# A change to a kernel

A Trainium2 kernel in raw Bass. Each change is traced through the code before it is run; then its result is given, and at the end why.

## The inputs

From the reference program:

~~~python
kernel_name = 'mk_seq_postln_d2_jaxref_r8_9cd775'
~~~

The reference program's inputs, by name, type and shape:

~~~text
L0_attn_x: float32 [1, 2048, 128]
L0_attn_Q_w: float32 [16, 128, 64]
L0_attn_Q_b: float32 [16, 64]
L0_attn_K_w: float32 [16, 128, 64]
L0_attn_K_b: float32 [16, 64]
L0_attn_V_w: float32 [16, 128, 64]
L0_attn_V_b: float32 [16, 64]
L0_attn_O_w: float32 [16, 64, 128]
L0_attn_O_b: float32 [128]
L0_ffn_w1_w: float32 [512, 128]
L0_ffn_w1_s: float32 [512]
L0_ffn_w2_w: float32 [512, 128]
L0_ffn_w2_s: float32 [512]
L0_ffn_h1_w: float32 [512, 512]
L0_ffn_h1_s: float32 [512]
L0_ffn_h2_w: float32 [512, 512]
L0_ffn_h2_s: float32 [512]
L0_ffn_w3_w: float32 [128, 512]
L0_ffn_w3_s: float32 [128]
L1_attn_wq: float32 [128, 128]
L1_attn_bq: float32 [128]
L1_attn_wk: float32 [128, 128]
L1_attn_bk: float32 [128]
L1_attn_wv: float32 [128, 128]
L1_attn_bv: float32 [128]
L1_attn_wo: float32 [128, 128]
L1_attn_bo: float32 [128]
L1_attn_wfq: float32 [128, 128]
L1_attn_bfq: float32 [128]
L1_attn_wfg: float32 [128, 128]
L1_attn_bfg: float32 [128]
L1_attn_up: float32 [16, 1, 8]
L1_attn_uz: float32 [16, 1, 8]
L1_ffn_W: float32 [128, 128]
L1_ffn_b: float32 [128]
L1_ffn_lora_down: float32 [4, 100]
L1_ffn_lora_up: float32 [50, 4]
L1_ffn_down_aux: float32 [100, 128]
L1_ffn_up_aux: float32 [128, 50]
~~~

## The kernel

This version passes the check below. Parts that the changes do not touch are left out, as marked.

~~~python
import math
from contextlib import ExitStack
import numpy as np
import concourse.bass as bass
from concourse import mybir
F32 = mybir.dt.float32
F16 = mybir.dt.float16
BF16 = mybir.dt.bfloat16
I32 = mybir.dt.int32
ALU = mybir.AluOpType
ACT = mybir.ActivationFunctionType
AX = mybir.AxisListType
P = 128
S = 2048
DM = 128
NT = S // P
QC = 512
# ... lines 18 to 27 left out
def build(nc, a, out):
# ... lines 29 to 32 left out
    xt = persist.enter_context(nc.sbuf_tensor("xt", [P, S], F32))
    yt = persist.enter_context(nc.sbuf_tensor("yt", [P, S], F32))
    ident = persist.enter_context(nc.sbuf_tensor("ident", [P, P], F32))
# ... lines 36 to 45 left out
    with ExitStack() as ctx:
        def sb(name, shape, dt=F32):
            return ctx.enter_context(nc.sbuf_tensor(name, shape, dt))
        def psum(name, shape, dt=F32):
            return ctx.enter_context(nc.psum_tensor(name, shape, dt))
        def sem(name):
            return ctx.enter_context(nc.semaphore(name))
# ... lines 53 to 95 left out
        ps_e = psum("ps_e", [P, 2, 2, QC])
# ... lines 97 to 169 left out
        def width(b):
# ... lines 171 to 282 left out
        def _(pool):
            pool.memset(ident[:, :], 0.0).then_inc(s_cst, 1)
            pool.memset(ahead[:, :], 0.0).then_inc(s_cst, 1)
            pool.wait_ge(s_cst, 2)
            pool.affine_select(out=ident[:, :], in_=ident[:, :], compare_op=ALU.not_equal, fill=1.0,
# ... lines 288 to 298 left out
            pool.tensor_copy(ident16[:, :], ident[:, :]).then_inc(s_id, 1)
            for g in range(4):
# ... lines 301 to 303 left out
                pool.tensor_copy(x_part[:, g, 0, :], xt[:, g * QC:(g + 1) * QC]).then_inc(s_hx, 1)
                pool.wait_ge(s_hx, g + 1)
                pool.tensor_tensor(x_part[:, g, 1, :], xt[:, g * QC:(g + 1) * QC], x_part[:, g, 0, :], ALU.subtract).then_inc(s_xs, 1)
# ... lines 307 to 382 left out
        def _(act):
# ... lines 384 to 386 left out
            for g in (1, 3):
                act.wait_ge(s_xt, g + 1)
                act.activation(xt[:, g * QC:(g + 1) * QC], x_bank(g), ACT.Copy).then_inc(s_xtc[g], 1)
            act.wait_ge(s_ld0["k"], 32)
            act.wait_ge(s_ld0["q"], 32)
            for i in range(8):
                n, c = "kq"[i % 2], i // 2
                act.wait_ge(s_pj, i + 1)
                act.activation(hi[n][:, 0, c * QC:(c + 1) * QC], ps_e[:, i % 4 // 2, i % 2], ACT.Identity,
                               bias=(bk if n == "k" else bq)[:, 0:1]).then_inc(s_pjh, 1)
            for g in range(4):
                act.wait_ge(s_pj, 9 + g)
                act.activation(v[:, 0, 4 * g:4 * g + 4, :].rearrange("p t d -> p (t d)"), ps_e[:, g // 2, g % 2], ACT.Copy)\
                    .then_inc(s_pjv, 1)
            def exps(turn):
# ... lines 402 to 409 left out
                act.activation(probs[:, turn % RING, :, o:], ps_e[:, turn % 2, :, o:], ACT.Exp, scale=1.0 / math.sqrt(D0))\
# ... lines 411 to 437 left out
            def empty(op):
# ... lines 439 to 447 left out
                elif kind == "v":
# ... lines 449 to 454 left out
                elif kind == "wt":
# ... lines 456 to 473 left out
        def _(pe):
            def proj(out, p, i):
                n, c = "kq"[i % 2], i // 2
                if p == 0:
# ... lines 478 to 480 left out
                    return pe.matmul(out, w, xt[:, c * QC:(c + 1) * QC], start=True, stop=True)
# ... lines 482 to 490 left out
            def values(out, p, g):
# ... lines 492 to 495 left out
                for t in range(4):
                    tokens = slice(t * P, (t + 1) * P)
                    if p == 0:
                        mm = pe.matmul(out[:, tokens], xt[:, (4 * g + t) * P:(4 * g + t + 1) * P],
# ... lines 500 to 505 left out
            def max_products(b):
                u, t, c = BLOCKS[b]
                p, qc = divmod(u, NQ)
                w = width(b)
# ... lines 510 to 518 left out
            def use_y(op):
# ... lines 520 to 524 left out
                if kind == "mt":
                    pe.wait_ge(s_rm, i + 1)
                    last = pe.transpose(ps_y[0:16, 0:P], rowmax[:, :, :, :].rearrange("p h r t -> p (h r t)"), ident[:, :])
                elif kind == "qk":
                    last = proj(ps_y[:, :], *divmod(i, 8))
                elif kind == "v":
                    last = values(ps_y, *divmod(i, 4))
                elif kind == "wt":
# ... lines 533 to 539 left out
                elif kind == "bound":
# ... lines 541 to 546 left out
                elif kind == "sum":
# ... lines 548 to 553 left out
                elif i + 1 == NU:
# ... lines 555 to 564 left out
            def scores(turn, xs):
# ... lines 566 to 570 left out
                out = ps_e[:, turn % 2]
# ... lines 572 to 591 left out
            def maxima(turn, first):
                u, kt = TURNS[turn]
                o = off(u % NQ, kt)
                for h in range(2):
                    row = 64 * h + 32 * first
                    mm = pe.matmul(ps_e[:, turn % 2, h, o:], negone[row:row + 2, :], mrow[row:row + 2, u % 4, o:],
# ... lines 598 to 617 left out
            def x_features(g):
                pe.wait_ge(s_ldx[g], 16)
                for t in range(4):
                    tr = pe.transpose(x_bank(g)[:, t * P:(t + 1) * P], x_sb[:, 4 * g + t, :], ident[:, :])
                tr.then_inc(s_xt, 1)
            def first_proj(i):
# ... lines 624 to 627 left out
                proj(ps_e[:, i % 4 // 2, i % 2], 0, i).then_inc(s_pj, 1)
            def first_values(g):
                pe.wait_ge(s_pjl, 5 + g)
                values(ps_e[:, g // 2, g % 2], 0, g).then_inc(s_pj, 1)
# ... lines 632 to 676 left out
        def _(dve):
            for g in (0, 2):
                dve.wait_ge(s_xt, g + 1)
                dve.tensor_copy(xt[:, g * QC:(g + 1) * QC], x_bank(g)).then_inc(s_xtc[g], 1)
# ... lines 681 to 683 left out
            def first_low(i):
# ... lines 685 to 687 left out
                dve.scalar_tensor_tensor(lo[n][:, 0, cols], ps_e[:, i % 4 // 2, i % 2], (bk if n == "k" else bq)[:, 0:1],
                                         hi[n][:, 0, cols], ALU.add, ALU.subtract).then_inc(s_pjl, 1)
            def take_max(n, b):
                u, t, c = BLOCKS[b]
                dve.wait_ge(s_xp, n + 1)
                w = width(b)
# ... lines 694 to 710 left out
            def empty(op):
# ... lines 712 to 720 left out
                elif kind == "qk":
# ... lines 722 to 727 left out
                elif kind == "bound":
                    dve.wait_ge(s_yp, n + 1)
                    dve.reduce_sum(total[:, :], ps_y[:, 0:6 * NH].rearrange("p (r o) -> p r o", o=NH), AX.X).then_inc(s_yf, 1)
                elif kind == "sum":
# ... lines 732 to 735 left out
                elif kind == "yo":
# ... lines 737 to 755 left out
            def first_sums():
# ... lines 757 to 761 left out
                dve.tensor_scalar(yt[:, :], xt[:, :], obias[:, 0:1], None, ALU.add).then_inc(s_yi, 1)
            def mask_scores(turn):
                u, kt = TURNS[turn]
                if MASKED[turn]:
# ... lines 766 to 768 left out
                    x = ps_e[:, turn % 2, :, o:o + w]
# ... lines 770 to 787 left out
    NC = 4
    KB = S // NC
# ... lines 790 to 801 left out
    gd = nc.dram_tensor("w_rows", (R_M - R_W1, NC, NQ, H1, QC), BF16, kind="Internal").ap()
# ... lines 803 to 840 left out
    with ExitStack() as ctx:
        def sb(name, shape, dt=F32):
            return ctx.enter_context(nc.sbuf_tensor(name, shape, dt))
        def psum(name, shape, dt=F32):
            return ctx.enter_context(nc.psum_tensor(name, shape, dt))
        def sem(name):
            return ctx.enter_context(nc.semaphore(name))
# ... lines 848 to 882 left out
        uu = sb("uu", [P, NC, JB])
        f1 = sb("f1", [P, NC, JB])
        f0 = sb("f0", [P, NC, JB])
        gparts = {n: sb(f"parts_{n}", [P, 3, m, JB], BF16) for n, m in (("a", 1), ("w1", NC), ("w0", NC))}
# ... lines 887 to 1017 left out
        def _(pool):
# ... lines 1019 to 1027 left out
            def features_low(c):
                pool.wait_ge(s_tf, T_AT["n0", c] + 2)
                pool.wait_ge(s_xh, c + 1)
                pool.tensor_tensor(x_part[:, 1, :], xt[:, CHUNK[c]], x_part[:, 0, :], ALU.subtract).then_inc(s_xl, 1)
# ... lines 1032 to 1050 left out
            pool.tensor_copy(identb[:, :], ident[:, :])
# ... lines 1052 to 1066 left out
        def _(pe):
            def to_tokens(norm, c):
# ... lines 1069 to 1073 left out
                for t in range(4):
                    tr = pe.transpose(ps_t[:, t * P:(t + 1) * P], yt[:, (4 * c + t) * P:(4 * c + t + 1) * P], ident[:, :])
                tr.then_inc(s_tp, 1)
            def to_features(norm, c):
                pe.wait_ge(s_tf, T_AT[norm, c] + 1)
                for t in range(4):
                    tr = pe.transpose(ps_t[:, t * P:(t + 1) * P], xn[:, t, :] if norm == "n0" else x1t[:, 4 * c + t, :], ident[:, :])
# ... lines 1081 to 1137 left out
            def project(kind, c):
# ... lines 1139 to 1142 left out
                elif kind == "f":
# ... lines 1144 to 1149 left out
                if kind == "v":
                    for t in range(4):
                        mm = pe.matmul(out[:, t * P:(t + 1) * P], xt[:, (4 * c + t) * P:(4 * c + t + 1) * P],
                                       w1["wv"][:, :], start=True, stop=True)
                elif kind == "f":
                    mm = pe.matmul(out[:, :], w1["wfq"][:, :], mq[:, c % 2], start=True, stop=True)
                else:
                    mm = pe.matmul(out[:, :], w1["wq" if kind == "q" else "wk"][:, :], xt[:, CHUNK[c]], start=True, stop=True)
                mm.then_inc(s_jp, 1)
            def keep_busy(bank, times):
                for _ in range(times):
                    pe.matmul(bank[:, :], ident[:, :], xt[:, CHUNK[0]], start=True, stop=True)
# ... lines 1162 to 1194 left out
            keep_busy(ps_g[0], 1)
            to_tokens("n1", c)
            keep_busy(ps_g[0], 4)
# ... lines 1198 to 1216 left out
            keep_busy(ps_t, 15)
        @block.scalar
        def _(act):
# ... lines 1220 to 1222 left out
            def features_out(norm, c):
# ... lines 1224 to 1228 left out
                act.activation(xt[:, CHUNK[c]], ps_t[:, :], ACT.Copy).then_inc(s_tf, 1)
# ... lines 1230 to 1235 left out
            def gelu(c, k, o):
# ... lines 1237 to 1245 left out
                elif n == 0:
# ... lines 1247 to 1251 left out
            def projected(kind, c):
# ... lines 1253 to 1257 left out
                elif kind == "k":
# ... lines 1259 to 1311 left out
        def _(dve):
# ... lines 1313 to 1352 left out
            def residual(c):
                m = U_W[c, NH]
                dve.wait_ge(s_u, m + 1)
                dve.scalar_tensor_tensor(yt[:, CHUNK[c]], ps_u[m % 2][:, :], sc["w3"][:, 0:1], xt[:, CHUNK[c]],
# ... lines 1357 to 1447 left out
            for c in range(NC):
# ... lines 1449 to 1451 left out
            dve.scalar_tensor_tensor(f1[:, :, :], uu[:, :, :], -2.0, na[:, :, :].to_broadcast([P, NC, JB]), ALU.mult, ALU.mult)\
# ... lines 1453 to 1464 left out
    with ExitStack() as ctx:
        def sb(name, shape, dt):
            return ctx.enter_context(nc.sbuf_tensor(name, shape, dt))
        def psum(name, shape, dt=F32):
            return ctx.enter_context(nc.psum_tensor(name, shape, dt))
        def sem(name):
            return ctx.enter_context(nc.semaphore(name))
# ... lines 1472 to 1474 left out
        BU = HG * 4 * NC
# ... lines 1476 to 1502 left out
        ps_e = psum("ps_e1", [P, 2, 2, QC])
# ... lines 1504 to 1518 left out
        s_lp = sem("s_lp")
        s_lc = sem("s_lc")
# ... lines 1521 to 1531 left out
        STEPS = (("ct", 0), ("ct", 1), ("wo", 0), ("wo", 1), ("xt", 0), ("xt", 1), ("ct", 2), ("ff", 0), ("wo", 2),
                 ("ff", 1), ("xt", 2), ("ff", 2), ("ct", 3), ("wo", 3), ("xt", 3), ("ff", 3))
        PE_SLOT = {(0, 1): ("wo", 0), (0, 3): ("wo", 1), (2, 1): ("xt", 0), (2, 3): ("xt", 1), (3, 1): ("ct", 2),
                   (3, 3): ("ff", 0), (4, 1): ("wo", 2), (4, 3): ("ff", 1), (6, 1): ("xt", 2), (7, 1): ("ff", 2)}
# ... lines 1536 to 1570 left out
        DIFF = {b: n for n, b in enumerate([b for b in range(2 * NC, BU + LEAD) if b % 2 == 0] +
                                           [b for b in range(BU + LEAD, NU * BU) if b % (2 * NC) == 0])}
# ... lines 1573 to 1669 left out
        def _(act):
            def exps(e):
# ... lines 1672 to 1675 left out
                act.activation(probs[:, HG * (turn % 2) + hh], ps_e[:, e % 2], ACT.Exp).then_inc(s_ex, 1)
# ... lines 1677 to 1682 left out
            def copy_step(kind, c):
                k, m = STEP[kind, c]
                act.wait_ge(s_bp[k], m + 1)
                act.activation(ct[:, c % 2] if kind == "ct" else xt[:, c * QC:(c + 1) * QC], ps_r[:, k, :],
# ... lines 1687 to 1694 left out
            def weights_out(step):
                if step == 0:
                    for n, (dst, rows, cols) in enumerate(((w_t, P, DM), (ua_t, UD, P), (lu_t, RANK, UD), (ld_t, DD, RANK))):
                        act.wait_ge(s_lp, n + 1)
                        act.activation(dst[:, :], ps_e[0:rows, n // 2, n % 2, 0:cols], ACT.Copy).then_inc(s_lc, 1)
# ... lines 1700 to 1703 left out
                act.activation(dst[:, :], ps_e[0:rows, n // 2, n % 2, P:2 * P], ACT.Copy).then_inc(s_lc, 1)
# ... lines 1705 to 1723 left out
            copy_step("xt", 3)
        @block.tensor
        def _(pe):
            def max_block(out, b):
                u, n = divmod(b, BU)
                (hh, t), k = divmod(n // NC, 4), n % NC
# ... lines 1730 to 1733 left out
                if b in DIFF:
                    if b == 2 * NC:
                        pe.wait_ge(s_z, 16 * 2 * (64 - R_M))
                    if b == 2 * NC or b % (NQ * BU) == 0:
# ... lines 1738 to 1744 left out
            def ring(op):
# ... lines 1746 to 1750 left out
                elif kind == "mt":
                    pe.wait_ge(s_mhl, i + 1)
                    last = pe.transpose(ps_r[:, k, :].bitcast(BF16)[0:16 * HG, 0:P],
                                        maxhl[:, :, :, :].rearrange("p r c n -> p (r c n)"), identb[:, :])
                else:
                    pe.wait_ge(s_oc, i + 1)
                    for t in range(4):
                        last = pe.transpose(ps_r[:, k, t * P:(t + 1) * P], pv_raw[:, i % 2, t * P:(t + 1) * P], ident[:, :])
                last.then_inc(s_bp[k], 1)
            def scores(turn, hh):
                u, at = divmod(turn, TU)
                e = HG * turn + hh
                if at == 0 and hh == 0:
                    pe.wait_ge(s_mrd[u % 2], 32 * (u // 2 + 1))
                if e >= 2:
                    pe.wait_ge(s_ex, e - 1)
                for j in range(2):
                    mm = pe.matmul(ps_e[:, e % 2, j], krows[64 * j:64 * j + R_END, u // NQ % 2, hh, at * P:(at + 1) * P],
                                   qrows[64 * j:64 * j + R_END, u % 3, at * P // KB, hh, :], start=True, stop=True)
                mm.then_inc(s_st, 1)
            def pv(turn, j, first, last):
                u, at = divmod(turn, TU)
                pe.wait_ge(s_ex, HG * turn + HG)
                if at == 0 and j == 0 and u > 0:
                    pe.wait_ge(s_oc, u)
                for hh in range(HG):
                    mm = pe.matmul(ps_o[32 * hh:32 * hh + D1 + 1, first:last], v1[:, TU * j + at, HG * (u // NQ) + hh, :],
                                   probs[:, HG * (turn % 2) + hh, j, first:last], start=at == 0 and j == 0,
                                   stop=at == TU - 1 and j == 1, skip_group_check=True)
                if last == QC:
                    mm.then_inc(s_pv, 1)
            def pv_part(turn, hh):
                if turn < 0:
                    return
                if turn % TU == 0:
                    if hh == 1:
                        pv(turn, 0, 0, QC)
                    elif hh > 1:
                        pv(turn, 1, QC // 2 * (hh - 2), QC // 2 * (hh - 1))
                else:
                    pv(turn, hh // 2, QC // 2 * (hh % 2), QC // 2 * (hh % 2 + 1))
            def weight_step(n):
                if n == 0:
                    pe.wait_ge(s_ew, 128)
                    for i, (name, rows, cols) in enumerate((("w", P, DM), ("ua", P, UD), ("lu", UD, RANK), ("ld", RANK, DD))):
                        pe.transpose(ps_e[0:cols, i // 2, i % 2, 0:rows], end_w[name][:, :], ident[0:rows, 0:rows])\
                            .then_inc(s_lp, 1)
                    return
                pe.wait_ge(s_lc, 3 + n)
                lhs, rhs = ((ld_t, end_w["da"]), (lu_t, inner), (outer, ua_t))[n - 1]
                rows = (RANK, UD, P)[n - 1]
                pe.matmul(ps_e[0:rows, (n - 1) // 2, (n - 1) % 2, P:2 * P], lhs[:, :], rhs[:, :], start=True, stop=True)\
                    .then_inc(s_lp, 1)
            def copied(kind, c):
                k, m = STEP[kind, c]
                pe.wait_ge(s_bf[k], m + 1)
            def step(kind, c):
                bank, index = STEP[kind, c]
                out = ps_r[:, bank, :]
                pe.wait_ge(s_bf[bank], index)
                if kind == "ct":
                    k, m = RING_AT["fin", NU - NQ + c]
                    pe.wait_ge(s_bf[k], m + 1)
                elif kind == "wo":
                    copied("ct", c)
                elif kind == "ff":
                    copied("xt", c)
                    if c == 0:
                        pe.wait_ge(s_wt, 1)
                for t in range(4):
                    tile = out[:, t * P:(t + 1) * P]
                    if kind == "ct":
                        mm = pe.transpose(tile, ctxt[:, 4 * c + t, :], ident[:, :])
                    elif kind == "wo":
                        mm = pe.matmul(tile, ct[:, c % 2, t * P:(t + 1) * P], end_w["wo"][:, :], start=True, stop=True)
                    elif kind == "xt":
                        pe.wait_ge(s_nx, 4 * c + t + 1)
                        mm = pe.transpose(tile, x_sb[:, 4 * c + t, :], ident[:, :])
                    else:
                        mm = pe.matmul(tile, xt[:, (4 * c + t) * P:(4 * c + t + 1) * P], w_t[:, :], start=True, stop=True)
# ... lines 1831 to 1838 stand in the diff
            pe.wait_ge(s_cv, 1)
            for turn, ops in enumerate(TURNS):
                rest = list(ops)
                for hh in range(HG):
                    scores(turn, hh)
                    for op in rest[:1]:
                        ring(op)
                    pv_part(turn - 1, hh)
                    for op in rest[1:2]:
                        ring(op)
                    rest = rest[2:]
                    if turn >= (NU - 1) * TU and (turn % TU, hh) in PE_SLOT:
                        step(*PE_SLOT[turn % TU, hh])
                for op in rest:
                    ring(op)
                if turn == (NU - 1) * TU - 1:
                    step("ct", 0)
                    step("ct", 1)
            for j in range(2):
                pv(NU * TU - 1, j, 0, QC)
            ring(LAST)
            for kind in ("ct", "wo", "xt", "ff"):
                step(kind, NQ - 1)
        @block.vector
        def _(dve):
            dve.memset(ps_o[:, :], 0.0).then_inc(s_cv, 1)
            dve.memset(maxpart[:, :], -3e38).then_inc(s_cv, 1)
            def split_max(u):
                for k in range(3):
                    dve.wait_ge(s_bf[k], UNIT_END[u][k])
                if u >= 1:
                    k, m = RING_AT["mt", u - 1]
                    dve.wait_ge(s_bp[k], m + 1)
                dve.reduce_max(rowmax[:, :], maxpart[:, BU * (u % 2):BU * (u % 2) + BU].rearrange("p (n c) -> p n c", c=NC), AX.X)\
                    .then_inc(s_rm, 1)
                dve.wait_ge(s_rm, 2 * u + 1)
                peak = rowmax[:, :].rearrange("p (a n) -> p a n", a=1).to_broadcast([P, 2, HG * 4])
                dve.tensor_scalar(maxhl[:, 0], peak, HEADROOM, None, ALU.add).then_inc(s_rm, 1)
                dve.wait_ge(s_rm, 2 * u + 2)
                dve.scalar_tensor_tensor(maxhl[:, 1], peak, HEADROOM, maxhl[:, 0], ALU.add, ALU.subtract)\
                    .then_inc(s_mhl, 1)
            def ring(op):
                kind, i, k, m = op
                if kind == "max" and i in DIFF:
                    return
                dve.wait_ge(s_bp[k], m + 1)
                if kind == "max" and i in DIFF_OF:
                    at, n = i % (2 * BU), DIFF_OF[i]
                    k1, m1 = RING_OF[i - 1]
                    dve.wait_ge(s_bf[k1], m1 + 1)
                    if n >= 2:
                        k2, m2 = RING_OF[JOINS[n - 2]]
                        dve.wait_ge(s_bf[k2], m2 + 1)
                    dve.tensor_tensor_reduce(out=larger[:, n % 2, :], in0=ps_r[:, k, :], in1=over[:, n % 2, :], scale=1.0, scalar=-3e38,
                                             op0=ALU.add, op1=ALU.max, accum_out=maxpart[:, at:at + 1]).then_inc(s_bf[k], 1)
                elif kind == "max":
                    at = i % (2 * BU)
                    dve.reduce_max(maxpart[:, at:at + 1], ps_r[:, k, :], AX.X).then_inc(s_bf[k], 1)
                elif kind == "mt":
                    if i >= 2:
                        dve.wait_ge(s_mrd[i % 2], 32 * (i // 2))
                    dve.tensor_copy(maxrow[:, i % 2, :], ps_r[:, k, :].bitcast(BF16)[0:16 * HG, 0:P]).then_inc(s_bf[k], 1)
                else:
                    g, qc = divmod(i, NQ)
                    x = ps_r[:, k, :].rearrange("p (t h c) -> p t h c", h=HG, c=32)
                    if i >= 1:
                        k1, m1 = RING_AT["fin", i - 1]
                        dve.wait_ge(s_bf[k1], m1 + 1)
                    dve.reciprocal(rden[:, :, :, :], x[:, :, :, D1:D1 + 1]).then_inc(s_rd, 1)
                    dve.wait_ge(s_rd, i + 1)
                    dve.tensor_tensor(ctxt[:, 4 * qc:4 * qc + 4, 32 * g:32 * g + 32]
                                      .rearrange("p t (h d) -> p t h d", d=D1), x[:, :, :, 0:D1],
                                      rden[:, :, :, :].to_broadcast([P, 4, HG, D1]), ALU.mult).then_inc(s_bf[k], 1)
            linked = [0]
            def link(ins):
                linked[0] += 1
                ins.then_inc(s_dv, 1)
                dve.wait_ge(s_dv, linked[0])
            def copy_step(kind, c):
                k, m = STEP[kind, c]
# ... lines 1919 to 1922 left out
                dve.tensor_copy(ct[:, c % 2] if kind == "ct" else xt[:, c * QC:(c + 1) * QC], ps_r[:, k, :]).then_inc(s_bf[k], 1)
            def statistics(kind, c):
# ... lines 1925 to 1928 left out
                else:
                    dve.wait_ge(s_rb, c + 1)
                    k1, n1 = STEP["xt", c]
# ... lines 1932 to 1972 left out
            copy_step("xt", 0)
            normalize("wo", 1)
            copy_step("xt", 1)
# ... lines 1976 to 1982 left out
            copy_step("xt", 2)
# ... lines 1984 to 2006 left out
~~~

## The check

Each version is built for the chip and then run in the instruction-level simulator with its race detector on. The run must end, and the outputs must be finite and agree with the reference within bounds. A version can fail by a data race, a semaphore race, a deadlock, NaN or inf, wrong values, a read of memory that it has not written, or a refusal by the build. The simulator fills memory that was never written with NaN and refuses most reads of bytes that still belong to an earlier tile.

## Change 1, to the kernel above

~~~diff
--- before.py
+++ after.py
@@ -1831,8 +1831,14 @@
                 mm.then_inc(s_bp[bank], 1)
             for _ in range(3):
                 pe.matmul(ps_e[:, 1, 1, :], ident[:, :], xt[:, 0:QC], start=True, stop=True)
+            def keep_busy(width):
+                pe.matmul(ps_e[:, 1, 1, QC - width:QC], ident[:, :], xt[:, 0:width], start=True, stop=True)
             for n, op in enumerate(BEFORE):
                 ring(op)
+                if n < 2 * NC:
+                    keep_busy(2 * P)
+                elif n % 4 == 1:
+                    keep_busy(P)
                 if n in (8, 16, 24, 32):
                     weight_step(n // 8 - 1)
             pe.wait_ge(s_lc, 7)
~~~

### Trace

1. The single hunk has three parts.
 - It defines `keep_busy(width)` on the PE queue: a matmul of `ident` with `xt[:, 0:width]` into `ps_e[:, 1, 1, QC - width:QC]`, with no increment.
 - For n = 0..7 it calls `keep_busy(2 * P)`, touching columns 256:512.
 - For later n with n % 4 == 1 (9, 13, 17, ...) it calls `keep_busy(P)`, touching columns 384:512. All calls sit between `ring(op)` and `weight_step`.

2. Operands. `ident` is [128, 128] F32 and `xt[:, 0:256]` is F32. The output is [128, 256] or [128, 128] F32 in PSUM. `ps_e1` is [P, 2, 2, 512] F32, so each (i, j) pair is exactly one 2 KiB bank. Outputs start at byte 1024 or 1536 and end at 2048, within bank (1, 1). These are legal, and no space is added.

3. Does the new read of `xt` meet a writer? The three existing warm-up matmuls already read `xt[:, 0:QC]`, a superset, just before. In this phase `xt` is written by `copy_step("xt", c)`, which waits for `s_bp` from the PE's step "xt". That step is issued much later on the same PE queue, from the last unit. The matmuls complete in program order, so the new reads precede those writes.

4. Are values in `ps_e` harmed? `weight_step(0)`, at n = 8, writes `ps_e[0:cols, i // 2, i % 2, 0:rows]`. Its i = 3 item is "ld", rows = RANK, going to bank (1, 1), columns 0:RANK. The source is transposed by a `[rows, rows]` identity slice, so RANK is at most 128. Columns 384:512 are disjoint. `start=True` clears written-bits over the bank but not its data, and nothing accumulates onto that transpose. The numbers survive.

5. Other weight steps. `weight_step(1)`, `(2)` and `(3)` target banks (0, 0), (0, 1) and (1, 0), columns 128:256. None is bank (1, 1), so those results and their ACT reads never share a bank with `keep_busy`.

6. Who reads bank (1, 1) from another engine? ACT does in `weights_out(0)`: for n = 3, `act.wait_ge(s_lp, 4)` and then `act.activation(dst[:, :], ps_e[0:rows, n // 2, n % 2, 0:cols], ACT.Copy).then_inc(s_lc, 1)`. Each of the four transposes has its own bank, so before the change ACT reads one bank while PE fills another.

7. Trip by trip around that read. n = 0..7: `keep_busy(256)` precedes the transposes in PE order, and the fourth `s_lp` increment comes after them, so ACT is ordered behind. n = 8: `ring`, no filler, then `weight_step(0)` raises `s_lp` to 4. n = 9: `ring(op)`, then 9 % 4 == 1 and `keep_busy(P)` writes bank (1, 1) in all four quadrants. The first PE wait on `s_lc`, which covers the ACT read, is `pe.wait_ge(s_lc, 3 + n)` with n = 1, value 4, in `weight_step(1)` at n = 16.

8. Could the ring at n = 9 order it? The ring has three banks (`range(3)` in `split_max`). If it rotates, reuse at n = 9 needs the release of about op 6. The first 2*NC = 8 blocks are outside `DIFF` and are released by DVE, not by ACT. A release that passed through ACT's queue could cover n = 13 through op 10, but not n = 9. The ring's own lines and the place of `weights_out(0)` on ACT are left out; the printed waits give no edge from the fourth copy to n = 9.

9. Does column disjointness save it? The Trainium skill's PSUM page says that a TensorE write and a ScalarE read of one bank and 32-partition quadrant at once raise a collision even at disjoint columns. The ACT read spans partitions from 0 and the filler spans 0:128, so quadrant 0 is shared. The access at n = 9 can meet the copy.

10. Later fillers. At n = 17, 21 and onward, `s_lc` >= 4 has been waited for, so bank (1, 1) has no ACT reader. The first `scores` writes to it follow on the same queue. No semaphore count changes, so no deadlock or semaphore race arises.

11. Weighing: values, memory and counts hold. The fault is the unordered same-bank pair, PE `keep_busy(P)` at n = 9 against ACT's copy of "ld". It should be reported as a race unless the detector judges by bytes alone, which leaves some room for a pass. The forecast is a PSUM bank conflict.

Verdict before the run: it fails with a data race (chance of passing: 30 in 100).

### Result

The version failed with a data race.

~~~text
PsumBankConflict: PSUM bank conflict (core 0): Activation READ(ps_e1) and the earlier PE WRITE(ps_e1) both use PSUM bank 3, partitions 0-31, and nothing orders them: the earlier instruction is PE instruction #5553 and engine Activation is only synchronized with PE instructions through #5551.
Prior Instruction I-15804 :  PE Matmult out=[dt.float32@ps_e1_set+1920:[[2048, 128], [1, 128]]] in=[dt.float32@xt_set:[[2048, 128], [1, 128]], dt.float32@ident_set:[[128, 128], [1, 128]]] start_tensor_calc=True stop_tensor_calc=True tile_size=(128, 128) tile_position=(0, 0) 
Current Instruction I-13730 : ACT Activation wait:S[s_lp]>=4 out=[dt.float32@ld_t_set:[[4, 100], [1, 4]]] in=[dt.float32@ps_e1_set+1536:[[2048, 100], [1, 4]], 0, 1, 0] func=ActivationFunctionType.Copy  update:S[s_lc]++1
~~~

## Trying a fix

Steps 7 and 9 found it: PE #5553, offset 1920 = 1536 + 384, is the filler at n = 9; ACT's offset 1536 is the `ld_t` copy. n = 13 is equally unordered. Fillers must follow the `s_lc` >= 4 wait at n = 16; an earlier wait risks deadlock.

~~~diff
--- before.py
+++ after.py
@@ -1838,5 +1838,5 @@
                 if n < 2 * NC:
                     keep_busy(2 * P)
-                elif n % 4 == 1:
+                elif n > 16 and n % 4 == 1:
                     keep_busy(P)
                 if n in (8, 16, 24, 32):
~~~

The fillers at n = 9 and 13 go; those at n = 0..7 and from n = 17 stay. The first precede the transposes on PE, the later ones follow the wait for all four copies, and later weight steps use other banks. No wait, count or memory is added. The remaining risk is a conflict hidden by the first, such as an unprinted access to `xt` or bank (1, 1). Chance of passing: 92 in 100.

The patched version passed the check.

The run confirms that the patched version passes in the simulator; it was not run on a chip. The patch cures the reported conflict and adds no wait, but gives up the fillers at n = 9 and 13. "n = 13 is equally unordered" and "risks deadlock" guess at left-out lines. "Fillers must follow" is too strong: one at n = 8, before `weight_step(0)`, would precede the transposes in PE order.

## Why change 1 failed

The deciding rule comes from the message and from the Trainium skill's PSUM page: a TensorE write and a ScalarE read need an order by bank and quadrant, whatever their columns. Before the change, the warm-up matmuls preceded the transposes in PE order, and `scores` came after `pe.wait_ge(s_lc, 7)`. A chip would be harmed when the two accesses overlap in time: error 1004 and possibly wrong read data (not run).

The trace in hindsight. The forecast was right. Step 7 decided it with the filler at n = 9, and step 9 supplied the bank rule; both hold. Step 8 rests on left-out lines and on "If it rotates"; the failing result confirms that nothing ordered the reported write, but says nothing about n = 13, and the patched version drops both fillers, so its pass does not settle that either. The doubt in step 11, whether the detector "judges by bytes alone", is settled: it reports accesses with disjoint columns.

To carry over. When a matmul is added to a PSUM bank that another engine also reads or writes, check that it is ordered before or after each of those accesses, directly or through a chain of waits, wherever bank and quadrant are shared, even where columns are disjoint.
